# Layer norm feeding 16-head attention and a sign-weight projection, with residuals

A Trainium2 kernel in Tile, and a series of changes to it. Each change is traced through the code, then its result is given.

The operands of the query, key and value projections, and the projected queries and keys, are split into high and low float32r parts, and a group of four heads is held in `KB` and one of three `QBS` tiles as 48 data rows per parity plus pad rows. `m_unit` computes scores for the row maximum, `c_path` writes the negated maximum into the query pad rows, `s_unit` recomputes shifted scores and applies Exp, and `av_unit` accumulates values and the denominator column in `avp`. A prologue and ten lead-in steps fill the pipeline; the main loop then follows the strings `RAMP` and `PATTERN`, and `run_due` issues the work registered for each step with `at`. The wrappers `pe`, `ve`, `ac`, `sy` and `po` keep each engine's instructions in program order, while tracked dependencies and tile slots order the engines against each other.

## The reference

~~~python
import numpy as np
import jax
import jax.numpy as jnp
def _softmax(x, axis=-1):
    return jax.nn.softmax(x, axis=axis)
def _gelu(x):
    return jax.nn.gelu(x, approximate=True)
def _silu(x):
    return jax.nn.silu(x)
def _sigmoid(x):
    return jax.nn.sigmoid(x)
def _layernorm(x, axis=-1, eps=1e-05):
    m = jnp.mean(x, axis=axis, keepdims=True)
    v = jnp.var(x, axis=axis, keepdims=True)
    return (x - m) / jnp.sqrt(v + eps)
def _scatter_add(tgt, idx, src, axis=0):
    return tgt.at[idx].add(src)
def _segment_sum(src, seg, n):
    return jax.ops.segment_sum(src, seg, n)
kernel_name = 'mk_prb_d1_jaxref_r4_e641d0'
def setup_inputs(seed: int=0):
    np.random.seed(seed)
    _w = jnp.asarray
    def _L0_attn_setup():
        import jax, jax.numpy as jnp
        import numpy as np
        B, S, H, NH = (1, 1024, 256, 16)
        DH = H // NH
        def _split_heads(x):
            b, s, h = x.shape
            return jnp.transpose(x.reshape(b, s, NH, DH), (0, 2, 1, 3))
        key = jax.random.key(seed)
        ks = jax.random.split(key, 9)
        sc = 0.02
        return {'queries': jax.random.normal(ks[0], (B, S, H), jnp.float32), 'keys': jax.random.normal(ks[1], (B, S, H), jnp.float32), 'values': jax.random.normal(ks[2], (B, S, H), jnp.float32), 'Wq_w': jax.random.normal(ks[3], (H, H), jnp.float32) * sc, 'Wq_b': jax.random.normal(ks[4], (H,), jnp.float32) * sc, 'Wk_w': jax.random.normal(ks[5], (H, H), jnp.float32) * sc, 'Wk_b': jax.random.normal(ks[6], (H,), jnp.float32) * sc, 'Wv_w': jax.random.normal(ks[7], (H, H), jnp.float32) * sc, 'Wv_b': jax.random.normal(ks[8], (H,), jnp.float32) * sc}
    _L0_attn_in = _L0_attn_setup()
    def _L0_ffn_setup():
        import jax, jax.numpy as jnp
        import numpy as np
        MAX_VAL = 100.0
        key = jax.random.key(seed)
        k1, k2, k3 = jax.random.split(key, 3)
        B, S, D_IN, D_OUT = (4, 2048, 256, 256)
        x = jax.random.normal(k1, (B, S, D_IN), dtype=jnp.float32)
        weights = jax.random.normal(k2, (D_OUT, D_IN), dtype=jnp.float32)
        scale = jnp.ones((D_OUT,), dtype=jnp.float32)
        bias = jax.random.normal(k3, (D_OUT,), dtype=jnp.float32)
        return {'x': x, 'weights': weights, 'scale': scale, 'bias': bias}
    _L0_ffn_in = _L0_ffn_setup()
    _d = {'L0_attn_queries': _L0_attn_in['queries'], 'L0_attn_keys': _L0_attn_in['keys'], 'L0_attn_values': _L0_attn_in['values'], 'L0_attn_Wq_w': _L0_attn_in['Wq_w'], 'L0_attn_Wq_b': _L0_attn_in['Wq_b'], 'L0_attn_Wk_w': _L0_attn_in['Wk_w'], 'L0_attn_Wk_b': _L0_attn_in['Wk_b'], 'L0_attn_Wv_w': _L0_attn_in['Wv_w'], 'L0_attn_Wv_b': _L0_attn_in['Wv_b'], 'L0_ffn_weights': _L0_ffn_in['weights'], 'L0_ffn_scale': _L0_ffn_in['scale'], 'L0_ffn_bias': _L0_ffn_in['bias']}
    _x0 = _d['L0_attn_queries']
    _d['L0_attn_queries'] = jax.random.normal(jax.random.fold_in(jax.random.key(seed), 1), (16, 1024, 256), dtype=_x0.dtype)
    del _x0
    return _d
def reference(L0_attn_queries, L0_attn_keys, L0_attn_values, L0_attn_Wq_w, L0_attn_Wq_b, L0_attn_Wk_w, L0_attn_Wk_b, L0_attn_Wv_w, L0_attn_Wv_b, L0_ffn_weights, L0_ffn_scale, L0_ffn_bias):
    def _L0_attn_ref(queries, keys, values, Wq_w, Wq_b, Wk_w, Wk_b, Wv_w, Wv_b):
        import jax, jax.numpy as jnp
        import numpy as np
        B, S, H, NH = (1, 1024, 256, 16)
        DH = H // NH
        def _split_heads(x):
            b, s, h = x.shape
            return jnp.transpose(x.reshape(b, s, NH, DH), (0, 2, 1, 3))
        q = jax.nn.relu(queries @ Wq_w.T + Wq_b)
        k = jax.nn.relu(keys @ Wk_w.T + Wk_b)
        v = jax.nn.relu(values @ Wv_w.T + Wv_b)
        qh, kh, vh = (_split_heads(q), _split_heads(k), _split_heads(v))
        score = jnp.einsum('bhsd,bhtd->bhst', qh, kh) / jnp.sqrt(jnp.float32(DH))
        attn = jax.nn.softmax(score, axis=-1)
        a = jnp.einsum('bhst,bhtd->bhsd', attn, vh)
        a = jnp.transpose(a, (0, 1, 3, 2)).reshape(q.shape[0], q.shape[1], q.shape[2])
        return a + queries
    def _L0_ffn_ref(x, weights, scale, bias):
        import jax, jax.numpy as jnp
        import numpy as np
        MAX_VAL = 100.0
        w = (weights >= 0.0).astype(x.dtype) * 2.0 - 1.0
        y = jnp.einsum('bsi,oi->bso', x, w)
        y = y * scale + bias
        y = jnp.clip(y, -MAX_VAL, MAX_VAL)
        return y
    x = L0_attn_queries
    xn = _layernorm(x, axis=-1)
    x = x + _L0_attn_ref(xn, L0_attn_keys, L0_attn_values, L0_attn_Wq_w, L0_attn_Wq_b, L0_attn_Wk_w, L0_attn_Wk_b, L0_attn_Wv_w, L0_attn_Wv_b) + _L0_ffn_ref(xn, L0_ffn_weights, L0_ffn_scale, L0_ffn_bias)
    return x
_drawn_inputs = setup_inputs
def setup_inputs(seed=0):
    import zlib
    import numpy as np
    out = dict(_drawn_inputs(seed))
    spreads = {'L0_ffn_scale': (1.0, 0.2)}
    factors = {'L0_attn_keys': 8.0,
     'L0_attn_values': 8.0,
     'L0_attn_Wq_w': 8.0,
     'L0_attn_Wq_b': 8.0,
     'L0_attn_Wk_w': 8.0,
     'L0_attn_Wk_b': 55.889,
     'L0_attn_Wv_w': 8.0,
     'L0_attn_Wv_b': 64.0}
    for name, (base, spread) in spreads.items():
        noise = np.random.default_rng([zlib.crc32(name.encode()), seed]).standard_normal(out[name].shape)
        drawn = base * np.exp(spread * noise) if base else spread * noise
        out[name] = jnp.asarray(drawn.astype(out[name].dtype))
    for name, factor in factors.items():
        out[name] = (out[name] * factor).astype(out[name].dtype)
    return out
~~~

## The kernel

This version passes the check below.

~~~python
from contextlib import ExitStack
import concourse.bass as bass
import concourse.tile as tile
from concourse import mybir
from concourse.masks import make_identity
from concourse._compat import with_exitstack
F32 = mybir.dt.float32
F32R = mybir.dt.float32r
AF = mybir.ActivationFunctionType
ALU = mybir.AluOpType
AX = mybir.AxisListType
PSUM = bass.MemoryType.PSUM
DRAM = bass.MemoryType.DRAM
P = 128
LEAD = 10
EXTRA = 4
PATTERN = "DSMSMSSADCSMSMSSA"
RAMP = "DSMSMSSADCSMSMSSMA"
AV_LAG = 1
class InOrder:
    def __init__(self, tc, engine):
        self._tc, self._engine = tc, engine
    def __getattr__(self, name):
        method = getattr(self._engine, name)
        def call(*args, **kwargs):
            return self._tc.keep_in_program_order(method(*args, **kwargs))
        return call
@with_exitstack
def kernel_body(
    ctx: ExitStack,
    tc: tile.TileContext,
    x_in: bass.AP,
    keysT: bass.AP,
    valuesT: bass.AP,
    wqT: bass.AP,
    bq: bass.AP,
    wkT: bass.AP,
    bk: bass.AP,
    wvT: bass.AP,
    bv: bass.AP,
    wfT: bass.AP,
    fscale: bass.AP,
    fbias: bass.AP,
    out: bass.AP,
    NB: int,
):
    nc = tc.nc
    S = 1024
    H = 256
    NH = 16
    DH = 16
    HALF = 512
    NTT = S // P
    NG = NH // 4
    NHG = NB * NG * 2
    NSTEP = NHG * NTT
    RMAX = 3 * DH
    RALL = RMAX + 2
    cp = ctx.enter_context(tc.tile_pool(name="cp", bufs=1))
    ld = ctx.enter_context(tc.tile_pool(name="ld", bufs=2))
    wk = ctx.enter_context(tc.tile_pool(name="wk", bufs=2))
    pr_ = ctx.enter_context(tc.tile_pool(name="probs", bufs=10))
    dr = ctx.enter_context(tc.tile_pool(name="dr", bufs=2, space=DRAM))
    ps = ctx.enter_context(tc.tile_pool(name="ps", bufs=3, space=PSUM))
    psm = ctx.enter_context(tc.tile_pool(name="psm", bufs=2, space=PSUM))
    psa = ctx.enter_context(tc.tile_pool(name="psa", bufs=1, space=PSUM))
    pe = InOrder(tc, nc.tensor)
    ve = InOrder(tc, nc.vector)
    ac = InOrder(tc, nc.scalar)
    sy = InOrder(tc, nc.sync)
    po = InOrder(tc, nc.gpsimd)
    ident = cp.tile([P, P], F32, name="ident")
    make_identity(nc, ident)
    pick_z = cp.tile([P, 4 * DH], F32, name="pick_z")
    pick_n = cp.tile([P, 4 * DH], F32, name="pick_n")
    def make_picks():
        cols = ident.rearrange("k (j r) -> k j r", r=32)
        for t, src in (
            (pick_z, cols[:, :, DH : DH + 1].to_broadcast([P, 4, DH])),
            (pick_n, cols[:, :, 0:DH]),
        ):
            po.tensor_copy(t.rearrange("k (j d) -> k j d", d=DH), src)
    nhalf = cp.tile([P, 4], F32, name="nhalf")
    po.memset(nhalf, -0.5)
    def column(src, name):
        t = cp.tile([P, 2], F32, name=name)
        sy.dma_start(t, src.rearrange("(m p) -> p m", p=P))
        return t
    def load_x(b, e, queue):
        t = ld.tile([P, 4, H], F32, name="xres", bufs=4)
        queue.dma_start(
            t, x_in[b, e * HALF : (e + 1) * HALF, :].rearrange("(p jj) c -> p jj c", jj=4)
        )
        return t
    def fetch_w(src, raw):
        sy.dma_start(raw, src.rearrange("(k p) o -> p k o", p=P))
    def fetch_T(src, e, raw):
        sy.dma_start(
            raw, src.rearrange("(k p) s -> p k s", p=P)[:, :, e * HALF : (e + 1) * HALF]
        )
    def split(raw, hi, lo, hi_eng, lo_eng):
        for k in range(2):
            (hi_eng.copy if hi_eng is ac else hi_eng.tensor_copy)(hi[k], raw[:, k])
            lo_eng.tensor_tensor(lo[k], raw[:, k], hi[k].bitcast(F32), ALU.subtract)
        return hi, lo
    def halves(t):
        return [t[:, 0], t[:, 1]]
    def spare():
        t = pr_.tile([P, HALF], F32R, name="pt")
        return t
    PRODS = ((0, 0), (0, 1), (1, 0))
    def proj_T(w, xT, bias, m, dst, engs):
        acc = ps.tile([P, HALF], F32, name="ps")
        n = 0
        for a, c in PRODS:
            for k in range(2):
                pe.matmul(
                    acc,
                    w[a][k][:, m * P : (m + 1) * P],
                    xT[c][k],
                    start=(n == 0),
                    stop=(n == 5),
                )
                n += 1
        hi_eng, lo_eng = engs
        q32 = wk.tile([P, HALF], F32, name="q32")
        ac.activation(q32, acc, AF.Relu, bias=bias[:, m : m + 1])
        if hi_eng is ac:
            ac.activation(dst[:, 0], acc, AF.Relu, bias=bias[:, m : m + 1])
        elif hi_eng is ve:
            ve.tensor_scalar(dst[:, 0], acc, bias[:, m : m + 1], 0.0, ALU.add, ALU.max)
        else:
            hi_eng.tensor_copy(dst[:, 0], q32)
        lo_eng.tensor_tensor(dst[:, 1], q32, dst[:, 0].bitcast(F32), ALU.subtract)
    SEG_Q = (0, 1, 0)
    SEG_K = (0, 0, 1)
    KB = cp.tile([P, 2, 2, 2, 2, 2, HALF], F32R, name="KB")
    V = cp.tile([P, NTT, NH, DH + 1], F32, name="V")
    avp = psa.tile([P, HALF], F32, name="avp")
    QBS = [cp.tile([P, 2, 2, HALF], F32R, name=f"QB{i}") for i in range(3)]
    k_hl = dr.tile([2, 2, H, HALF], F32, name="k_hl", bufs=1)
    x_tiles = {}
    def k_proj(e, m, engs=(po, po), stored=(0, 1)):
        kk = wk.tile([P, 2, HALF], F32R, name="qsp", bufs=3)
        proj_T(WkT, kT[e], bkc, m, kk, engs)
        for h in stored:
            hl_store(k_hl[:, e], kk, m, h)
        return kk
    def hl_store(dst, src, m, h):
        r0 = m * P + h * 64
        sy.dma_start(
            dst[:, r0 : r0 + 64].rearrange("l p s -> p l s"),
            src[h * 64 : (h + 1) * 64].bitcast(F32),
        )
    def expand(dst, src, g, halves_, seg_of):
        for par in range(2):
            r0 = g * 64 + par * 32
            for seg in range(3):
                r = par * 64 + seg * DH
                sy.dma_start(
                    dst(r, par).bitcast(F32),
                    src[seg_of[seg], halves_, r0 : r0 + 32].rearrange(
                        "e (d pr) s -> d e (pr s)", pr=2
                    ),
                )
    def kb_load(g, e0=0, e1=2):
        def dst(r, par):
            return KB[r : r + DH, par, g // 2, e0:e1, g % 2].rearrange(
                "d e pr s -> d e (pr s)"
            )
        expand(dst, k_hl, g, slice(e0, e1), SEG_K)
    def zero_rows(g):
        for e in range(2):
            for par in range(2):
                po.memset(
                    KB[64 - par * 64 : 128 - par * 64, par, g // 2, e, g % 2].bitcast(F32), 0.0
                )
    def sel_tile(seg_of):
        t = pr_.tile([P, 2, 2, P], F32R, name="pt")
        ve.memset(t.bitcast(F32), 0.0)
        cols = ident[:, 0:64].rearrange("k (par d pr) -> k par d pr", par=2, pr=2)
        for pr in range(2):
            for seg in range(3):
                ve.tensor_copy(
                    t[:, pr, seg_of[seg]].rearrange("k (par r) -> k par r", par=2)[
                        :, :, seg * DH : (seg + 1) * DH
                    ],
                    cols[:, :, :, pr],
                )
        return t
    def spread(sel, pr, hl):
        acc = ps.tile([P, HALF], F32, name="ps")
        for part in range(2):
            pe.matmul(acc, sel[:, pr, part], hl[:, part], start=(part == 0), stop=(part == 1))
        return acc
    def k_spread(e, kk):
        for pr in range(2):
            acc = spread(sel_k, pr, kk)
            ac.copy(KB[0:RMAX, 0, 0, e, 0, pr], acc[0:RMAX])
            ve.tensor_copy(KB[64 : 64 + RMAX, 1, 0, e, 0, pr], acc[64 : 64 + RMAX])
    def q_spread(qsp):
        QB[0, 0] = QBS[0]
        for pr in range(2):
            acc = spread(sel_q, pr, qsp)
            if pr == 0:
                ac.copy(QBS[0][:, 0, pr], acc)
            else:
                ve.tensor_copy(QBS[0][:, 0, pr], acc)
    def pad_tile(value):
        t = pr_.tile([DH, HALF], F32, name="pt")
        po.memset(t, value)
        return t
    def pad_keys(ones):
        for par in range(2):
            sy.dma_start(
                KB[par * 64 + RMAX : (par + 1) * 64, par]
                .rearrange("r m e g pr s -> r (m e g pr) s")
                .bitcast(F32),
                ones.unsqueeze(1).to_broadcast([DH, 16, HALF]),
            )
    def pad_queries(i, zeros=None):
        if zeros is None:
            zeros = wk.tile([DH, HALF], F32, name="avs")
            po.memset(zeros, 0.0)
        for par in range(2):
            sy.dma_start(
                QBS[i][par * 64 + RMAX : (par + 1) * 64]
                .rearrange("r e pr s -> r (e pr) s")
                .bitcast(F32),
                zeros.unsqueeze(1).to_broadcast([DH, 4, HALF]),
            )
    def ln_stats(b, e, jj):
        bx = boxes.setdefault((b, e), {})
        if jj == 0:
            bx["st"] = wk.tile([P, 4, 6], F32, name="bnst")
        ve.bn_stats(bx["st"][:, jj], x_tiles[b, e][:, jj])
    def ln_scale(b, e):
        bx = boxes[b, e]
        mv = wk.tile([P, 4, 2], F32, name="bnmv")
        for jj in range(4):
            ve.bn_aggr(mv[:, jj], bx["st"][:, jj])
        vpe = wk.tile([P, 4], F32, name="vpe")
        po.tensor_scalar(vpe, mv[:, :, 1], 1e-5, None, ALU.add)
        rs = wk.tile([P, 4], F32, name="rs")
        po.tensor_tensor(rs, vpe, nhalf, ALU.pow)
        bx["ln"] = mv, rs
    def ln_apply(b, e, mv, rs, eng):
        xt = x_tiles[b, e]
        xn = wk.tile([P, 4, H], F32, name="xn")
        for jj in range(4):
            eng.tensor_scalar(
                xn[:, jj], xt[:, jj], mv[:, jj, 0:1], rs[:, jj : jj + 1], ALU.subtract, ALU.mult
            )
        return xn
    def transposed(xn, xT, k, hi_eng, lo_eng):
        tp = ps.tile([P, HALF], F32, name="ps")
        for jj in range(4):
            pe.transpose(tp[:, jj * P : (jj + 1) * P], xn[:, jj, k * P : (k + 1) * P], ident)
        src = tp
        if lo_eng is po:
            src = wk.tile([P, HALF], F32, name="q32")
            ac.copy(src, tp)
        if hi_eng is ac:
            ac.copy(xT[:, 0, k], tp)
        else:
            hi_eng.tensor_copy(xT[:, 0, k], src)
        lo_eng.tensor_tensor(xT[:, 1, k], src, xT[:, 0, k].bitcast(F32), ALU.subtract)
    def ffn(xT, y, hb):
        acc = ps.tile([P, 2, H], F32, name="ps")
        for j2 in range(2):
            jj = hb * 2 + j2
            n = 0
            for c in range(2):
                for k in range(2):
                    pe.matmul(
                        acc[:, j2],
                        xT[:, c, k, jj * P : (jj + 1) * P],
                        WfT[:, k],
                        start=(n == 0),
                        stop=(n == 3),
                    )
                    n += 1
        ve.tensor_tensor(
            y[:, hb * 2 : hb * 2 + 2],
            acc,
            fsc.unsqueeze(1).to_broadcast([P, 2, H]),
            ALU.mult,
        )
    def residual(b, e, xn, y):
        xt = x_tiles[b, e]
        po.tensor_tensor(y, y, fbi.unsqueeze(1).to_broadcast([P, 4, H]), ALU.add)
        po.tensor_scalar(y, y, -100.0, 100.0, ALU.max, ALU.min)
        po.tensor_tensor(xt, xt, xn, ALU.add)
        po.tensor_tensor(xt, xt, y, ALU.add)
    q_hl = {}
    QB = {}
    def qb_load(b, g, e0=0, e1=2):
        QB[b, g] = QBS[(b * NG + g) % 3]
        def dst(r, par):
            return QB[b, g][r : r + DH, e0:e1].rearrange("d e pr s -> d e (pr s)")
        expand(dst, q_hl[b], g, slice(e0, e1), SEG_Q)
    agenda = {}
    def at(step, fn, *args):
        agenda.setdefault(step, []).append((fn, args))
    def run_due(step):
        for k in sorted(agenda):
            if k <= step:
                for fn, args in agenda.pop(k):
                    fn(*args)
    boxes = {}
    def st_stats(b, e):
        for jj in range(4):
            ln_stats(b, e, jj)
        ln_scale(b, e)
    def st_apply(b, e, eng=po):
        bx = boxes[b, e]
        bx["xn"] = ln_apply(b, e, *bx["ln"], eng)
        bx["xT"] = wk.tile([P, 2, 2, HALF], F32R, name="xT")
    def st_trans(b, e, k, engs=(po, po)):
        transposed(boxes[b, e]["xn"], boxes[b, e]["xT"], k, *engs)
    def st_proj(b, e, m, engs=(po, po), stored=(0, 1)):
        xT = boxes[b, e]["xT"]
        qsp = wk.tile([P, 2, HALF], F32R, name="qsp", bufs=3)
        parts = [[xT[:, c, k] for k in range(2)] for c in range(2)]
        proj_T(WqT, parts, bqc, m, qsp, engs)
        if b not in q_hl:
            q_hl[b] = dr.tile([2, 2, H, HALF], F32, name="q_hl")
        for h in stored:
            hl_store(q_hl[b][:, e], qsp, m, h)
        boxes[b, e]["qsp", m] = qsp
        return qsp
    def st_store(b, e, m):
        sy.dma_start(
            q_hl[b][:, e, m * P : (m + 1) * P].rearrange("l p s -> p l s"),
            boxes[b, e].pop(("qsp", m)).bitcast(F32),
        )
    def st_ffn(b, e, hb):
        bx = boxes[b, e]
        if hb == 0:
            bx["y"] = wk.tile([P, 4, H], F32, name="y", bufs=1)
        ffn(bx["xT"], bx["y"], hb)
    def st_res(b, e):
        residual(b, e, boxes[b, e]["xn"], boxes[b, e]["y"])
    v32s = {}
    def vprep(e, hb):
        vt = vT[e]
        acc = ps.tile([P, 2, H], F32, name="ps")
        for j2 in range(2):
            tt = hb * 2 + j2
            n = 0
            for c, a in PRODS:
                for k in range(2):
                    pe.matmul(
                        acc[:, j2],
                        vt[c][k][:, tt * P : (tt + 1) * P],
                        WvT[a][k],
                        start=(n == 0),
                        stop=(n == 5),
                    )
                    n += 1
        v32 = wk.tile([P, 2, H], F32, name="q32")
        ac.copy(v32, acc)
        po.tensor_tensor(v32, v32, bvr.unsqueeze(1).to_broadcast([P, 2, H]), ALU.add)
        t0 = e * 4 + hb * 2
        v32s[t0] = v32
    def vrelu(e, hb):
        t0 = e * 4 + hb * 2
        ac.activation(
            V[:, t0 : t0 + 2, :, 0:DH],
            v32s.pop(t0).rearrange("p t (h d) -> p t h d", d=DH),
            AF.Relu,
        )
    def m_unit(nm, part):
        hg, t = divmod(nm, NTT)
        bg, e = divmod(hg, 2)
        b, g = divmod(bg, NG)
        pr, jj = divmod(t, 4)
        if t == 0 and part == 0:
            mts[hg] = wk.tile([P, 2, 2, 4, 2], F32, name="mt")
        t_q = QB[b, g]
        mp = psm.tile([P, 2, HALF], F32, name="mp")
        for par in range(2):
            r0 = par * 64
            pe.matmul(
                    mp[:, par],
                    t_q[r0 : r0 + RMAX, e, pr, jj * P : (jj + 1) * P],
                    KB[r0 : r0 + RMAX, par, g // 2, part, g % 2, pr],
                    start=True,
                    stop=True,
                )
        ve.tensor_reduce(mts[hg][:, :, pr, jj, part], mp, AX.X, ALU.max)
    mts = {}
    def row_max(hg):
        mt = mts.pop(hg)
        m1 = wk.tile([P, 16], F32, name="m1")
        ve.tensor_reduce(m1, mt.rearrange("p a c j t -> p (a c j) t"), AX.X, ALU.max)
        return m1
    def c_path(hg, m1):
        bg, e = divmod(hg, 2)
        b, g = divmod(bg, NG)
        tp = ps.tile([16, P], F32, name="ps")
        pe.transpose(tp, m1, ident)
        ch = wk.tile([16, 2, P], F32R, name="ch")
        ac.mul(ch[:, 0], tp, -1.0)
        ve.scalar_tensor_tensor(
            ch[:, 1], tp, -1.0, ch[:, 0].bitcast(F32), ALU.mult, ALU.subtract
        )
        for par in range(2):
            for part in range(2):
                row = par * 64 + RMAX + part
                sy.dma_start(
                    QB[b, g][row : row + 1, e]
                    .rearrange("o pr (jj p) -> o (pr jj) p", p=P)
                    .bitcast(F32),
                    ch[par * 8 : (par + 1) * 8, part].bitcast(F32),
                )
    probs = {}
    def s_unit(n, j):
        hg, t = divmod(n, NTT)
        bg, e = divmod(hg, 2)
        b, g = divmod(bg, NG)
        pr, par = divmod(j, 2)
        sp = ps.tile([P, HALF], F32, name="ps")
        pe.matmul(
                sp,
                KB[:, par, g // 2, t // 4, g % 2, pr, (t % 4) * P : (t % 4 + 1) * P],
                QB[b, g][:, e, pr],
                start=True,
                stop=True,
            )
        pt = pr_.tile([P, HALF], F32, name="pt")
        ac.activation(pt, sp, AF.Exp, scale=0.25)
        probs[n, j] = pt
    def av_unit(n):
        hg, t = divmod(n, NTT)
        g = (hg // 2) % NG
        for j in reversed(range(4)):
            pe.matmul(
                    avp[j * 32 : j * 32 + DH + 1],
                    V[:, t, g * 4 + j, :],
                    probs.pop((n, j)),
                    start=(t == 0),
                    stop=(t == NTT - 1),
                    tile_position=(0, j * 32),
                )
    avs = {}
    numer = {}
    rzb = {}
    def av_evac(hg):
        bg, e = divmod(hg, 2)
        if e == 0:
            avs[bg] = wk.tile([P, S], F32, name="avs")
        ac.copy(
            avs[bg][:, e * HALF : (e + 1) * HALF].rearrange("q (p jj) -> q jj p", jj=4),
            avp.rearrange("q (jj p) -> q jj p", jj=4),
        )
    def norm_gather(bg):
        b, g = divmod(bg, NG)
        m, gp = divmod(g, 2)
        a = avs.pop(bg)
        if gp == 0:
            numer[b, m] = wk.tile([P, S], F32, name="numer", bufs=1)
            rzb[b, m] = wk.tile([P, S], F32, name="rzb", bufs=1)
        nt = numer[b, m]
        z = wk.tile([P, 32], F32, name="z")
        for j in range(4):
            sy.dma_start(
                z[j * 32 : (j + 1) * 32],
                a[j * 32 + DH : j * 32 + DH + 1].rearrange("o (q s) -> o q s", s=32),
            )
        for j in range(4):
            r = gp * 64 + j * DH
            sy.dma_start(nt[r : r + DH], a[j * 32 : j * 32 + DH])
        zs[bg] = z
    def norm_recip(bg):
        rz = wk.tile([P, 32], F32, name="rz")
        ve.reciprocal(rz, zs.pop(bg))
        rd = dr.tile([4, S], F32, name="rd")
        sy.dma_start(rd.rearrange("j (q s) -> (j q) s", s=32), rz)
        rds[bg] = rd
    def norm_bcast(bg):
        b, g = divmod(bg, NG)
        m, gp = divmod(g, 2)
        zt, rd = rzb[b, m], rds.pop(bg)
        for j in range(4):
            r = gp * 64 + j * DH
            sy.dma_start(zt[r : r + DH], rd[j : j + 1].to_broadcast([DH, S]))
    def norm_finish(b, m, r0, r1):
        nt, zt, xt = numer[b, m], rzb[b, m], x_tiles[b, m].rearrange("p jj c -> p (jj c)")
        rows = slice(r0, r1)
        po.tensor_tensor(nt[rows], nt[rows], zt[rows], ALU.mult)
        po.tensor_tensor(nt[rows], nt[rows], xt[rows], ALU.add)
        sy.dma_start(out_rows(b, m)[rows], nt[rows])
    def out_rows(b, m):
        return out[b, m * HALF : (m + 1) * HALF, :].rearrange("(p jj) c -> p (jj c)", jj=4)
    def normalize(n, bg):
        b, g = divmod(bg, NG)
        at(n + 1, norm_gather, bg)
        at(n + 4, norm_recip, bg)
        at(n + 6, norm_bcast, bg)
        if bg == NB * NG - 2:
            at(n + 9, norm_finish, b, g // 2, 0, 64)
        elif g % 2 == 1:
            at(n + 9, norm_finish, b, g // 2, 0, P)
    def last_half(bg, e):
        b, g = divmod(bg, NG)
        m = g // 2
        nt, zt, xt = numer[b, m], rzb[b, m], x_tiles[b, m].rearrange("p jj c -> p (jj c)")
        zp = ps.tile([P, HALF], F32, name="ps")
        np_ = ps.tile([P, HALF], F32, name="ps")
        a = avs[bg][:, e * HALF : (e + 1) * HALF]
        pe.matmul(zp[64:P], pick_z, a, start=True, stop=True)
        pe.matmul(np_[64:P], pick_n, a, start=True, stop=True)
        for c0, eng in ((0, po), (H, ve)):
            cols = slice(e * HALF + c0, e * HALF + c0 + H)
            y, z, x = nt[64:P, cols], zt[64:P, cols], xt[64:P, cols]
            ve.reciprocal(z, zp[64:P, c0 : c0 + H])
            ve.tensor_tensor(y, np_[64:P, c0 : c0 + H], z, ALU.mult)
            eng.tensor_tensor(y, y, x, ALU.add)
            sy.dma_start(out_rows(b, m)[64:P, cols], y)
    zs, rds = {}, {}
    ve.memset(avp, 1.0)
    def pair(name, bufs=2, dtype=F32):
        t = wk.tile([P, 2, HALF], dtype, name=name, bufs=bufs)
        return t
    k_raw = []
    for e in range(2):
        raw = ld.tile([P, 2, HALF], F32, name="xres", bufs=4)
        k_raw.append(raw)
    x_tiles[0, 0] = load_x(0, 0, sy)
    wk_raw = wk.tile([P, 2, H], F32, name="q32")
    wq_raw = wk.tile([P, 2, H], F32, name="q32")
    fetch_w(wkT, wk_raw)
    fetch_T(keysT, 0, k_raw[0])
    bkc = column(bk, "bkc")
    fetch_w(wqT, wq_raw)
    bqc = column(bq, "bqc")
    fetch_T(keysT, 1, k_raw[1])
    v_raw = [pair("numer", 1), pair("rzb", 1)]
    fetch_T(valuesT, 0, v_raw[0])
    wv_raw = wk.tile([P, 2, H], F32, name="avs")
    fetch_w(wvT, wv_raw)
    x_tiles[0, 1] = load_x(0, 1, sy)
    wk_parts = wk.tile([P, 2, 2, H], F32R, name="y", bufs=1)
    wv_parts = wk.tile([P, 2, 2, H], F32R, name="avs")
    wq_parts = cp.tile([P, 2, 2, H], F32R, name="WqT")
    bvr = cp.tile([P, H], F32, name="bvr")
    def parts_of(t):
        return halves(t[:, 0]), halves(t[:, 1])
    sel_k = sel_tile((0, 0, 1))
    sel_q = sel_tile((0, 1, 0))
    ones, zeros = pad_tile(1.0), pad_tile(0.0)
    vT = []
    def v_split(e, hi_eng, lo_eng):
        vT.append(
            split(v_raw[e], [spare(), spare()], [spare(), spare()], hi_eng, lo_eng)
        )
    st_stats(0, 0)
    WkT = split(wk_raw, *parts_of(wk_parts), ac, ve)
    kT = [split(k_raw[0], *parts_of(QBS[2]), ac, ve)]
    st_apply(0, 0, ve)
    WqT = split(wq_raw, *parts_of(wq_parts), ac, ve)
    kk0 = k_proj(0, 0, (ac, ve), ())
    st_trans(0, 0, 0, (ac, ve))
    st_trans(0, 0, 1, (ac, ve))
    k_spread(0, kk0)
    sy.dma_start(bvr, bv.unsqueeze(0).to_broadcast([P, H]))
    fetch_T(valuesT, 1, v_raw[1])
    kT.append(split(k_raw[1], *parts_of(QBS[1]), ac, ve))
    st_stats(0, 1)
    st_apply(0, 1, po)
    qsp0 = st_proj(0, 0, 0, (ac, ve), ())
    kk1 = k_proj(1, 0, (ac, ve), ())
    q_spread(qsp0)
    k_spread(1, kk1)
    hl_store(k_hl[:, 0], kk0, 0, 1)
    hl_store(k_hl[:, 1], kk1, 0, 1)
    hl_store(q_hl[0][:, 0], qsp0, 0, 1)
    WvT = split(wv_raw, *parts_of(wv_parts), ac, po)
    v_split(0, ac, po)
    po.memset(V[:, :, :, DH : DH + 1], 1.0)
    fsc = cp.tile([P, H], F32, name="fsc")
    fbi = cp.tile([P, H], F32, name="fbi")
    WfT = cp.tile([P, 2, H], F32R, name="WfT")
    wf = []
    def ffn_loads():
        raw = wk.tile([P, 2, H], F32, name="avs")
        fetch_w(wfT, raw)
        wf.append(raw)
        for t, src in ((fsc, fscale), (fbi, fbias)):
            sy.dma_start(t, src.unsqueeze(0).to_broadcast([P, H]))
    def ffn_signs():
        w = wf[0]
        po.tensor_scalar(w, w, 0.0, 2.0, ALU.is_ge, ALU.mult)
        po.tensor_scalar(WfT, w, -1.0, None, ALU.add)
    L0 = -LEAD
    at(L0, kb_load, 1)
    at(L0 + 3, st_trans, 0, 1, 0, (ac, po))
    at(L0 + 3, st_trans, 0, 1, 1, (ac, po))
    at(L0 + 3, pad_keys, ones)
    at(L0 + 3, pad_queries, 0, zeros)
    at(L0 + 5, st_proj, 0, 1, 0, (ac, po))
    at(L0 + 5, qb_load, 0, 0, 1, 2)
    at(L0 + 5, zero_rows, 0)
    at(L0 + 5, v_split, 1, ac, po)
    at(L0 + 6, ffn_loads)
    at(L0 + 6, zero_rows, 1)
    at(1, vprep, 1, 0)
    at(1, vprep, 1, 1)
    at(2, vrelu, 1, 0)
    at(3, vrelu, 1, 1)
    at(1, pad_queries, 1)
    at(6, pad_queries, 2)
    at(3, k_proj, 0, 1)
    at(4, kb_load, 2)
    at(5, kb_load, 3)
    at(6, st_proj, 0, 0, 1)
    at(8, st_proj, 0, 1, 1)
    at(-1, ffn_signs)
    at(10, st_ffn, 0, 0, 0)
    at(12, st_ffn, 0, 0, 1)
    at(13, st_res, 0, 0)
    at(-2, zero_rows, 2)
    at(16, st_ffn, 0, 1, 0)
    at(18, st_ffn, 0, 1, 1)
    at(19, st_res, 0, 1)
    at(2, zero_rows, 3)
    at(60, make_picks)
    def fetch_x(b, e):
        x_tiles[b, e] = load_x(b, e, sy)
    def begin_batch(b):
        n0 = (b - 1) * 64
        for e in range(2):
            n = n0 + (11 if b == 1 else 4) + 18 * e
            at(n - 2, fetch_x, b, e)
            for jj in range(4):
                at(n + 2 + jj, ln_stats, b, e, jj)
            at(n + 6, ln_scale, b, e)
            at(n + 6, st_apply, b, e)
            at(n + 11, st_trans, b, e, 0)
            at(n + 12, st_trans, b, e, 1)
            for m in range(2):
                at(n + 16 + 2 * m, st_proj, b, e, m, (po, po), ())
                at(n + 18 + 2 * m, st_store, b, e, m)
            at(n + 19, st_ffn, b, e, 0)
            at(n + 21, st_ffn, b, e, 1)
            at(n + 22, st_res, b, e)
    pend = {}
    def m_next(k, part):
        if k >= NSTEP:
            return
        m_unit(k, part)
        if part == 1:
            if k % NTT == NTT - 1:
                pend[k // NTT] = row_max(k // NTT)
            nxt = k // 16 + 1
            if k % 16 == 11 and nxt < NB * NG:
                qb_load(nxt // NG, nxt % NG)
    def c_next():
        for hg in list(pend):
            c_path(hg, pend.pop(hg))
    def a_next(n):
        if not 0 <= n < NSTEP:
            return
        av_unit(n)
        if n % NTT == NTT - 1:
            hg = n // NTT
            av_evac(hg)
            if hg >= NHG - 2:
                at(n + 1, last_half, hg // 2, hg % 2)
            elif hg % 2 == 1:
                normalize(n, hg // 2)
    units = iter([(k, part) for k in range(NSTEP) for part in range(2)])
    def m_token():
        unit = next(units, None)
        if unit:
            m_next(*unit)
    for k in range(LEAD):
        run_due(k - LEAD)
        m_token()
        c_next()
        m_token()
    vprep(0, 0)
    vprep(0, 1)
    vrelu(0, 0)
    k_proj(1, 1, (ac, po))
    vrelu(0, 1)
    for n0 in range(0, NSTEP + AV_LAG, 2):
        if n0 < NSTEP - 64 and n0 % 64 == 0:
            begin_batch(n0 // 64 + 1)
        ss = [(n0 + i // 4, 3 - i % 4) for i in range(8)]
        aa = [n0 - AV_LAG, n0 + 1 - AV_LAG]
        dd = [n0, n0 + 1]
        for c in RAMP if n0 < 2 * EXTRA else PATTERN:
            if c == "S":
                n, j = ss.pop(0)
                if n < NSTEP:
                    s_unit(n, j)
            elif c == "M":
                m_token()
            elif c == "A":
                a_next(aa.pop(0))
            elif c == "C":
                c_next()
            elif c == "D":
                run_due(dd.pop(0))
    run_due(NSTEP + 100)
    assert not agenda
_INS = [
    "L0_attn_queries",
    "L0_attn_keys",
    "L0_attn_values",
    "L0_attn_Wq_w",
    "L0_attn_Wq_b",
    "L0_attn_Wk_w",
    "L0_attn_Wk_b",
    "L0_attn_Wv_w",
    "L0_attn_Wv_b",
    "L0_ffn_weights",
    "L0_ffn_scale",
    "L0_ffn_bias",
]
_TRANSPOSED = {
    "L0_attn_keys",
    "L0_attn_values",
    "L0_attn_Wq_w",
    "L0_attn_Wk_w",
    "L0_attn_Wv_w",
    "L0_ffn_weights",
}
_PERMUTED = {
    "L0_attn_Wq_w": (4, 1, 2, 2, 16),
    "L0_attn_Wq_b": (4, 1, 2, 2, 16),
    "L0_attn_Wk_w": (4, 1, 2, 2, 16),
    "L0_attn_Wk_b": (4, 1, 2, 2, 16),
}
def build(nc, arrays, nb):
    args = []
    for name, a in arrays.items():
        args.append(
            nc.dram_tensor(name, a.shape, mybir.dt.from_np(a.dtype), kind="ExternalInput").ap()
        )
    args.append(
        nc.dram_tensor("out_0_dram", (nb, 1024, 256), F32, kind="ExternalOutput").ap()
    )
    with tile.TileContext(nc) as tc:
        kernel_body(tc, *args, nb)
def kernel(**inputs):
    import numpy as np
    import concourse.bacc as bacc
    from concourse.bass_utils import run_bass_kernel_spmd
    nc = bacc.Bacc("TRN2", target_bir_lowering=False, num_devices=1)
    arrays = {}
    for name in _INS:
        a = np.asarray(inputs[name])
        if name in _TRANSPOSED:
            a = a.reshape(a.shape[-2:]).T
        if name in _PERMUTED:
            r = a.reshape(a.shape[:-1] + _PERMUTED[name])
            r = np.moveaxis(r, (-2, -1, -4, -3), (-4, -3, -2, -1))
            a = r.reshape(a.shape)
        arrays[f"in_{name}_dram"] = np.ascontiguousarray(a)
    build(nc, arrays, arrays["in_L0_attn_queries_dram"].shape[0])
    r = run_bass_kernel_spmd(nc, [arrays], core_ids=[0])
    return r.results[0]["out_0_dram"]
~~~

## The check

Each version is built for the chip and then run in the instruction-level simulator with its race detector on. The run must end, and the outputs must be finite and agree with the reference within bounds. A version can fail by a data race (a PSUM bank conflict among them), a semaphore race, a deadlock, NaN or inf, wrong values, a read of memory that it has not written, or a refusal by the build. The simulator fills memory that was never written with NaN and refuses most reads of bytes that still belong to an earlier tile. Tile gives a tile its slot at its first write; tiles of one tag take their slots in the order in which the code first writes them, while other ready work may be reordered; a deadlock over slots is found when the kernel is built.

## Change 1, to the kernel above

~~~diff
--- before.py
+++ after.py
@@ -567,8 +567,6 @@
     sy.dma_start(bvr, bv.unsqueeze(0).to_broadcast([P, H]))
     fetch_T(valuesT, 1, v_raw[1])
     kT.append(split(k_raw[1], *parts_of(QBS[1]), ac, ve))
-    st_stats(0, 1)
-    st_apply(0, 1, po)
     qsp0 = st_proj(0, 0, 0, (ac, ve), ())
     kk1 = k_proj(1, 0, (ac, ve), ())
     q_spread(qsp0)
@@ -576,7 +574,9 @@
     hl_store(k_hl[:, 0], kk0, 0, 1)
     hl_store(k_hl[:, 1], kk1, 0, 1)
     hl_store(q_hl[0][:, 0], qsp0, 0, 1)
-    WvT = split(wv_raw, *parts_of(wv_parts), ac, po)
+    WvT = split(wv_raw, *parts_of(wv_parts), po, po)
+    st_stats(0, 1)
+    st_apply(0, 1, po)
     v_split(0, ac, po)
     po.memset(V[:, :, :, DH : DH + 1], 1.0)
     fsc = cp.tile([P, H], F32, name="fsc")
@@ -605,6 +605,8 @@
     at(L0 + 5, v_split, 1, ac, po)
     at(L0 + 6, ffn_loads)
     at(L0 + 6, zero_rows, 1)
+    at(0, vrelu, 0, 0)
+    at(1, vrelu, 0, 1)
     at(1, vprep, 1, 0)
     at(1, vprep, 1, 1)
     at(2, vrelu, 1, 0)
@@ -682,9 +684,7 @@
         m_token()
     vprep(0, 0)
     vprep(0, 1)
-    vrelu(0, 0)
     k_proj(1, 1, (ac, po))
-    vrelu(0, 1)
     for n0 in range(0, NSTEP + AV_LAG, 2):
         if n0 < NSTEP - 64 and n0 % 64 == 0:
             begin_batch(n0 // 64 + 1)
~~~

The change issues `st_stats(0, 1)` and `st_apply(0, 1)` after the `WvT` split, puts that split wholly on `po`, and moves `vrelu(0, 0)` and `vrelu(0, 1)` from around `k_proj(1, 1)` to agenda steps 0 and 1. Two things are to be checked: whether the `q32` written in `k_proj(1, 1)` can get a slot given `ac`'s program order, and whether `xn` is complete before `st_trans(0, 1)` reads it.

`vprep(0, 0)` and `vprep(0, 1)` each create a `v32` tile of tag `q32`, first written by `ac.copy(v32, acc)`. Pool `wk` has `bufs=2`, so both slots are taken. Each tile's last reader is the `ac.activation` of its `vrelu`, now issued by `run_due(0)` and `run_due(1)`. `k_proj(1, 1, (ac, po))` stands before that loop, and its `ac.activation(q32, acc, AF.Relu, bias=bias[:, m : m + 1])` needs a third slot.

`ac` keeps program order. The activation waits for a slot, the slot waits for `vrelu(0, 0)`, and `vrelu(0, 0)` stands behind the activation: the circle is closed. The stall reaches `ps` with its 3 slots: `acc` of `k_proj` holds one, the `sp` tiles of the first two `s_unit` calls hold two because their Exp is also behind on `ac`, and the third `s_unit` matmul has none.

`st_apply(0, 1, po)` writes all four `xn[:, jj]` in the prologue, and `st_trans(0, 1)` follows at step -7, ordered by the dependency on `xn`. That place holds; the deadlock over `q32` remains.

Verdict: it deadlocks.

Result: the version deadlocked.

~~~text
DeadlockException: Deadlock detected!
Tile q32_503 (needed by I-504, InstActivation from kernel.py::26) is waiting for a slot of tag 'q32' (without tag= or offset=, a tile's tag is its name) of pool 'wk' (bufs=2); all of that tag's slots are held by q32_476, q32_492.
Tile ps_526 (needed by I-527, InstMatmult from kernel.py::26) is waiting for a slot of tag 'ps' (without tag= or offset=, a tile's tag is its name) of pool 'ps' (bufs=3); all of that tag's slots are held by ps_496, ps_510, ps_518.
If the tiles on a line above must be live at the same time, raise bufs= for their tag or give some of them another tag.
  line 763, in kernel: build(nc, arrays, arrays["in_L0_attn_queries_dram"].shape[0])
  line 746, in build: with tile.TileContext(nc) as tc:
~~~

## Change 2, to the kernel above

~~~diff
--- before.py
+++ after.py
@@ -244,14 +244,16 @@
         rs = wk.tile([P, 4], F32, name="rs")
         po.tensor_tensor(rs, vpe, nhalf, ALU.pow)
         bx["ln"] = mv, rs
-    def ln_apply(b, e, mv, rs, eng):
-        xt = x_tiles[b, e]
-        xn = wk.tile([P, 4, H], F32, name="xn")
-        for jj in range(4):
-            eng.tensor_scalar(
-                xn[:, jj], xt[:, jj], mv[:, jj, 0:1], rs[:, jj : jj + 1], ALU.subtract, ALU.mult
-            )
-        return xn
+    def ln_apply(b, e, jj, eng):
+        mv, rs = boxes[b, e]["ln"]
+        eng.tensor_scalar(
+            boxes[b, e]["xn"][:, jj],
+            x_tiles[b, e][:, jj],
+            mv[:, jj, 0:1],
+            rs[:, jj : jj + 1],
+            ALU.subtract,
+            ALU.mult,
+        )
     def transposed(xn, xT, k, hi_eng, lo_eng):
         tp = ps.tile([P, HALF], F32, name="ps")
         for jj in range(4):
@@ -314,8 +316,10 @@
         ln_scale(b, e)
     def st_apply(b, e, eng=po):
         bx = boxes[b, e]
-        bx["xn"] = ln_apply(b, e, *bx["ln"], eng)
+        bx["xn"] = wk.tile([P, 4, H], F32, name="xn")
         bx["xT"] = wk.tile([P, 2, 2, HALF], F32R, name="xT")
+        for jj in range(4):
+            ln_apply(b, e, jj, eng)
     def st_trans(b, e, k, engs=(po, po)):
         transposed(boxes[b, e]["xn"], boxes[b, e]["xT"], k, *engs)
     def st_proj(b, e, m, engs=(po, po), stored=(0, 1)):
@@ -380,14 +384,14 @@
         t_q = QB[b, g]
         mp = psm.tile([P, 2, HALF], F32, name="mp")
         for par in range(2):
-            r0 = par * 64
+            rows = slice(0, P) if bg == 0 else slice(par * 64, par * 64 + RMAX)
             pe.matmul(
-                    mp[:, par],
-                    t_q[r0 : r0 + RMAX, e, pr, jj * P : (jj + 1) * P],
-                    KB[r0 : r0 + RMAX, par, g // 2, part, g % 2, pr],
-                    start=True,
-                    stop=True,
-                )
+                mp[:, par],
+                t_q[rows, e, pr, jj * P : (jj + 1) * P],
+                KB[rows, par, g // 2, part, g % 2, pr],
+                start=True,
+                stop=True,
+            )
         ve.tensor_reduce(mts[hg][:, :, pr, jj, part], mp, AX.X, ALU.max)
     mts = {}
     def row_max(hg):
@@ -422,12 +426,12 @@
         pr, par = divmod(j, 2)
         sp = ps.tile([P, HALF], F32, name="ps")
         pe.matmul(
-                sp,
-                KB[:, par, g // 2, t // 4, g % 2, pr, (t % 4) * P : (t % 4 + 1) * P],
-                QB[b, g][:, e, pr],
-                start=True,
-                stop=True,
-            )
+            sp,
+            KB[:, par, g // 2, t // 4, g % 2, pr, (t % 4) * P : (t % 4 + 1) * P],
+            QB[b, g][:, e, pr],
+            start=True,
+            stop=True,
+        )
         pt = pr_.tile([P, HALF], F32, name="pt")
         ac.activation(pt, sp, AF.Exp, scale=0.25)
         probs[n, j] = pt
@@ -550,6 +554,7 @@
     sel_k = sel_tile((0, 0, 1))
     sel_q = sel_tile((0, 1, 0))
     ones, zeros = pad_tile(1.0), pad_tile(0.0)
+    zero_rows(0)
     vT = []
     def v_split(e, hi_eng, lo_eng):
         vT.append(
@@ -559,16 +564,18 @@
     WkT = split(wk_raw, *parts_of(wk_parts), ac, ve)
     kT = [split(k_raw[0], *parts_of(QBS[2]), ac, ve)]
     st_apply(0, 0, ve)
-    WqT = split(wq_raw, *parts_of(wq_parts), ac, ve)
+    WqT = split(wq_raw, *parts_of(wq_parts), ac, po)
     kk0 = k_proj(0, 0, (ac, ve), ())
     st_trans(0, 0, 0, (ac, ve))
     st_trans(0, 0, 1, (ac, ve))
     k_spread(0, kk0)
+    pad_keys(ones)
+    pad_queries(0, zeros)
     sy.dma_start(bvr, bv.unsqueeze(0).to_broadcast([P, H]))
     fetch_T(valuesT, 1, v_raw[1])
-    kT.append(split(k_raw[1], *parts_of(QBS[1]), ac, ve))
+    kT.append(split(k_raw[1], *parts_of(QBS[1]), po, po))
     st_stats(0, 1)
-    st_apply(0, 1, po)
+    st_apply(0, 1)
     qsp0 = st_proj(0, 0, 0, (ac, ve), ())
     kk1 = k_proj(1, 0, (ac, ve), ())
     q_spread(qsp0)
@@ -576,8 +583,7 @@
     hl_store(k_hl[:, 0], kk0, 0, 1)
     hl_store(k_hl[:, 1], kk1, 0, 1)
     hl_store(q_hl[0][:, 0], qsp0, 0, 1)
-    WvT = split(wv_raw, *parts_of(wv_parts), ac, po)
-    v_split(0, ac, po)
+    WvT = [halves(wv_parts[:, 0]), halves(wv_parts[:, 1])]
     po.memset(V[:, :, :, DH : DH + 1], 1.0)
     fsc = cp.tile([P, H], F32, name="fsc")
     fbi = cp.tile([P, H], F32, name="fbi")
@@ -595,20 +601,24 @@
         po.tensor_scalar(WfT, w, -1.0, None, ALU.add)
     L0 = -LEAD
     at(L0, kb_load, 1)
-    at(L0 + 3, st_trans, 0, 1, 0, (ac, po))
-    at(L0 + 3, st_trans, 0, 1, 1, (ac, po))
-    at(L0 + 3, pad_keys, ones)
-    at(L0 + 3, pad_queries, 0, zeros)
-    at(L0 + 5, st_proj, 0, 1, 0, (ac, po))
-    at(L0 + 5, qb_load, 0, 0, 1, 2)
-    at(L0 + 5, zero_rows, 0)
+    at(L0 + 2, st_trans, 0, 1, 0, (ac, po))
+    at(L0 + 2, st_trans, 0, 1, 1, (ac, po))
+    at(L0 + 4, st_proj, 0, 1, 0, (ac, po))
+    at(L0 + 4, qb_load, 0, 0, 1, 2)
+    at(L0 + 4, split, wv_raw, *parts_of(wv_parts), ac, po)
+    at(L0 + 4, v_split, 0, ac, po)
     at(L0 + 5, v_split, 1, ac, po)
-    at(L0 + 6, ffn_loads)
-    at(L0 + 6, zero_rows, 1)
-    at(1, vprep, 1, 0)
-    at(1, vprep, 1, 1)
-    at(2, vrelu, 1, 0)
-    at(3, vrelu, 1, 1)
+    at(L0 + 7, ffn_loads)
+    at(L0 + 7, vprep, 0, 0)
+    at(L0 + 8, vprep, 0, 1)
+    at(L0 + 8, vrelu, 0, 0)
+    at(L0 + 9, vprep, 1, 0)
+    at(L0 + 9, vrelu, 0, 1)
+    at(0, vprep, 1, 1)
+    at(0, vrelu, 1, 0)
+    at(0, k_proj, 1, 1, (ac, po))
+    at(1, vrelu, 1, 1)
+    at(1, zero_rows, 1)
     at(1, pad_queries, 1)
     at(6, pad_queries, 2)
     at(3, k_proj, 0, 1)
@@ -620,11 +630,11 @@
     at(10, st_ffn, 0, 0, 0)
     at(12, st_ffn, 0, 0, 1)
     at(13, st_res, 0, 0)
-    at(-2, zero_rows, 2)
+    at(4, zero_rows, 2)
     at(16, st_ffn, 0, 1, 0)
     at(18, st_ffn, 0, 1, 1)
     at(19, st_res, 0, 1)
-    at(2, zero_rows, 3)
+    at(7, zero_rows, 3)
     at(60, make_picks)
     def fetch_x(b, e):
         x_tiles[b, e] = load_x(b, e, sy)
@@ -680,11 +690,6 @@
         m_token()
         c_next()
         m_token()
-    vprep(0, 0)
-    vprep(0, 1)
-    vrelu(0, 0)
-    k_proj(1, 1, (ac, po))
-    vrelu(0, 1)
     for n0 in range(0, NSTEP + AV_LAG, 2):
         if n0 < NSTEP - 64 and n0 % 64 == 0:
             begin_batch(n0 // 64 + 1)
~~~

The change reorders the prologue, moves the value work into the agenda, splits `ln_apply` by `jj`, and makes `m_unit` contract all 128 rows when `bg == 0`. Two things are to be checked: whether the rows of `KB` and `QBS[0]` added to that contraction are written and contribute zero, and whether the new order of first writes and last reads in tags `q32`, `avs` and `pt` lets every tile get its slot.

For `bg == 0`, `m_unit` takes rows 0 to 127. With `par` 0, `KB` rows 0–47 come from `k_spread`, 48–63 are ones from `pad_keys(ones)`, and 64–127 are zero from `zero_rows(0)`; with `par` 1 the 64-row halves swap. All are issued before the first `m_token()`. `QBS[0]` rows 48–63 and 112–127 are zero, from `pad_queries(0, zeros)` and the zero columns of `sel_q`. `qb_load` completes `e = 1` at step -6; its first reader is `k = 8` at step -2. `c_path` writes a half's shift rows after that half's `row_max`. Ones meet zeros, and zeros meet finite queries, so the added terms vanish.

On `ac`, `q32` sees two `vprep` copies, `vrelu(0, 0)`, a third copy, `vrelu(0, 1)`, a fourth, `vrelu(1, 0)`, then `k_proj(1, 1)`: two live at most. In `avs`, `ffn_loads` at -3 follows the `wv_raw` split at -6, and `pad_queries(1)` at 1 follows `ffn_signs` at -1. In `pt`, selectors and pads end in the prologue, spares end by step 0, and `s_unit` keeps at most 8 of 10.

Verdict: it passes the check.

Result: the version passed the check.

## Change 3, to the kernel above

~~~diff
--- before.py
+++ after.py
@@ -609,8 +609,8 @@
     at(1, vprep, 1, 1)
     at(2, vrelu, 1, 0)
     at(3, vrelu, 1, 1)
-    at(1, pad_queries, 1)
-    at(6, pad_queries, 2)
+    at(0, pad_queries, 1, zeros)
+    at(6, pad_queries, 2, zeros)
     at(3, k_proj, 0, 1)
     at(4, kb_load, 2)
     at(5, kb_load, 3)
@@ -682,9 +682,7 @@
         m_token()
     vprep(0, 0)
     vprep(0, 1)
-    vrelu(0, 0)
     k_proj(1, 1, (ac, po))
-    vrelu(0, 1)
     for n0 in range(0, NSTEP + AV_LAG, 2):
         if n0 < NSTEP - 64 and n0 % 64 == 0:
             begin_batch(n0 // 64 + 1)
~~~

The change has `pad_queries` for `QBS[1]` and `QBS[2]` reuse the `zeros` tile, the first one step earlier, and removes the calls `vrelu(0, 0)` and `vrelu(0, 1)`. Two things are to be checked: whether `zeros` can hold its `pt` slot until step 6 while `s_unit` still gets slots, and whether every part of `V` that `av_unit` reads has been written.

Tag `pt` has `bufs=10`. `sel_k`, `sel_q` and `ones` have their last readers issued by step -7, and the four spares of `v_split(0)` are last read by `vprep(0, 1)` before the main loop. When `s_unit` starts, `zeros` holds one slot and the spares of `v_split(1)` hold four. The four `pt` tiles of step 0 make 9. `run_due(1)` then issues `vprep(1, 0)` and `vprep(1, 1)`, the last readers of those spares. After that at most two steps of probabilities are live, 8 tiles plus `zeros`, again 9. `zeros` fits until step 6.

`V` is written by `po.memset(V[:, :, :, DH : DH + 1], 1.0)`, which covers column 16, and by `vrelu(1, 0)` and `vrelu(1, 1)`, whose `t0` of 4 and 6 covers `t` 4 to 7. Columns 0 to 15 of `t` 0 to 3 belonged to the two removed calls.

In the first pass, `a_next(0)` runs `av_unit(0)` with `t = 0`. Its first matmul takes `V[:, 0, 3, :]`, where 16 of 17 columns were never written. That read is invalid, and on a chip the sums would be wrong.

Verdict: it reads memory that it has not written, or goes out of bounds.

Result: the version read memory that it had not written, or went out of bounds.

~~~text
RuntimeError: Attempt to read data for sbuf tensor V_88 (id: 11) accessed memory that's partially uninitialized
~~~
